# A change to a kernel

A Trainium2 kernel in raw Bass. Each change is traced through the code before it is run; then its result is given, and at the end why.

## The inputs

From the reference program:

~~~python
kernel_name = 'mk_flamingo_gated_d1_seqx_r2_3d3e7c'
~~~

The reference program's inputs, by name, type and shape:

~~~text
x: float32 [8, 224, 1024]
ctx_2048: float32 [8, 750, 1024]
g_xattn: float32 [1]
g_ffn: float32 [1]
L0_xattn_Wq: float32 [1024, 1024]
L0_xattn_Wk: float32 [1024, 1024]
L0_xattn_Wv: float32 [1024, 1024]
L0_ffn_w1: float32 [2816, 1024]
L0_ffn_w2: float32 [2816, 1024]
L0_ffn_w3: float32 [1024, 2816]
~~~

## The kernel

This version passes the check below. Parts that the changes do not touch are left out, as marked.

~~~python
from contextlib import ExitStack
import concourse.bass as bass
from concourse import mybir
ALU = mybir.AluOpType
ACT = mybir.ActivationFunctionType
AX_X = mybir.AxisListType.X
F32 = mybir.dt.float32
F32R = mybir.dt.float32r
F16 = mybir.dt.float16
BF16 = mybir.dt.bfloat16
P = 128
B, S, D = 8, 224, 1024
SK = 750
NH, DH = 32, 32
F = 2816
KC = D // P
TOK = B * S
NT = TOK // P
KT, KW = 6, 125
G, HG = 4, 8
GC = HG * DH
U = G * B
NQ = 4 * KT
# ... lines 24 to 29 stand in the diff
FJ = F // P
CH = ((0, 512), (512, 512), (1024, 512), (1536, 256))
MP = 2 * P
NM = TOK // MP
# ... lines 34 to 38 left out
def wait(eng, sem, n):
    if not isinstance(n, int) or n > 0:
        eng.wait_ge(sem, n)
# ... lines 42 to 47 stand in the diff
    def sem(name):
        return top.enter_context(nc.semaphore(name))
    def sb(scope, name, shape, dt):
        return scope.enter_context(nc.sbuf_tensor(name, shape, dt))
    with top:
        ident = sb(top, "ident", [P, P], F32)
        identh = sb(top, "identh", [P, P], F16)
        ones = sb(top, "ones", [P, P], F32)
        mhalf = sb(top, "mhalf", [P, 16], F32)
        mone = sb(top, "mone", [P, HG], F32)
        lneps = sb(top, "lneps", [P, 1], F32)
        rmseps = sb(top, "rmseps", [P, 16], F32)
        gates = sb(top, "gates", [P, 2], F32)
        tanhs = sb(top, "tanhs", [P, 2], F32)
# ... lines 62 to 67 stand in the diff
            return v if dt == F32 else v.bitcast(dt)
        ab = ExitStack()
        wkraw = sb(ab, "wkraw", [P, KC, 512], F32)
        wkhi = sb(ab, "wkhi", [P, KC, 512], F32R)
        wklo = sb(ab, "wklo", [P, KC, 512], F32R)
        pa = ExitStack()
        wqraw = sb(pa, "wqraw", [P, 4, D], F32)
        wqhi = sb(pa, "wqhi", [P, KC, D], F32R)
        wqlo = sb(pa, "wqlo", [P, KC, D], F32R)
        xraw = sb(pa, "xraw", [P, 2, D], F32)
        xn = sb(pa, "xn", [P, D], F32)
        xhi = sb(pa, "xhi", [P, 2, D], F32R)
        xlo = sb(pa, "xlo", [P, 2, D], F32R)
# ... lines 81 to 108 left out
        krs = sb(pb, "krs", [P, HG], F32)
        oraw = sb(pb, "oraw", [P, 2, 2, HG, VW], F32)
        osum = sb(pb, "osum", [P, HG, DH], F32)
        oinv = sb(pb, "oinv", [P, HG], F32)
        oatt = sb(pb, "oatt", [P, 2, 2, HG, DH], F32)
# ... lines 114 to 132 stand in the diff
        sg = sb(pc, "sg", [P, 2, 512], F32)
        hf = sb(pc, "hf", [P, 2, 512], F32)
        hh = sb(pc, "hh", [P, 2, 2, 512], F16)
        pc.close()
        pd = ExitStack()
# ... lines 138 to 142 left out
        gates_in = sem("gates_in"); tanh_ready = sem("tanh_ready")
# ... lines 144 to 154 left out
        wk_in = sem("wk_in"); wkhi_ready = sem("wkhi_ready"); wklo_ready = sem("wklo_ready")
# ... lines 156 to 158 left out
        chi_ready = sem("chi_ready"); clo_ready = sem("clo_ready"); kv_ready = sem("kv_ready")
# ... lines 160 to 164 left out
        s_ready = sem("s_ready"); p_ready = sem("p_ready"); phi_ready = sem("phi_ready")
        plo_ready = sem("plo_ready"); pv_done = sem("pv_done"); o_ready = sem("o_ready")
        pool_step = sem("pool_step"); att_ready = sem("att_ready")
# ... lines 168 to 175 stand in the diff
        xnTh_ready = sem("xnTh_ready"); xnTl_ready = sem("xnTl_ready")
        w_in = [sem(f"w_in{i}") for i in range(2)]
        wneg_ready = sem("wneg_ready"); wquant_ready = sem("wquant_ready")
# ... lines 179 to 185 left out
        def tiles_of_x(eng, step):
            for i in range(2):
                step(i, i, False)
            with eng.Fori(1, NT // 2 - 1) as pair:
                for s in range(2):
                    step(pair * 2 + s, s, False)
            for i in (NT - 2, NT - 1):
                step(i, i % 2, i)
        def units(eng, unit, group=None):
# ... lines 195 to 212 stand in the diff
            return (k >= 2 or (k == 1 and r >= lag)) and k <= U or (k == U + 1 and r < lag)
        def behind(k, t, n):
# ... lines 215 to 220 stand in the diff
            for c in range(2):
                eng.wait_ge(q_saved[c], 32 * NT)
        def phase_b_over(eng):
            for s in range(2):
                eng.wait_ge(att_saved[s], 32 * (U // 2))
            eng.wait_ge(gall_ready, 1)
        block = top.enter_context(nc.Block())
        @block.sync
        def _(sp):
            sp.dma_start(gates[:, :], gates_d).then_inc(gates_in, 16)
            for i in range(2):
                sp.dma_start(xraw[:, i, :], x_d[i, :, :]).then_inc(x_in[i], 16)
            for kc in range(KC):
                if kc >= 4:
                    sp.wait_ge(wqlo_ready, kc - 3)
                sp.dma_start(wqraw[:, kc % 4, :], wq_d[:, kc, :]).then_inc(wq_in[kc % 4], 16)
            sp.dma_start(wkraw[:, :, :], wkv_d[0, :, :, :]).then_inc(wk_in, 16)
            def save_q(h, i, c):
                sp.wait_ge(qTa_ready, h + 1)
                sp.wait_ge(qTb_ready, h + 1)
                for g in range(2):
                    sp.dma_start(qst_d[2 * c + g, :, :, bass.ds(i * P, P)],
                                 qTs[:, c, HG * g:HG * g + HG, :]).then_inc(q_saved[c], 16)
            def step_a(i, par, last):
                if not last:
                    sp.wait_ge(xn_ready, i + 1)
                    sp.dma_start(xraw[:, par, :], x_d[i + 2, :, :]).then_inc(x_in[par], 16)
# ... lines 248 to 254 left out
            def load_ctx(T, slot, idx):
                wait(sp, clo_ready, T - 2)
                sp.dma_start(craw[:, slot, :, :], ctx_d[idx, :, :, :]).then_inc(ctx_in[slot], 16)
            def save_att(a, par):
                sp.wait_ge(att_ready, 2 * a + 2)
                for qt, n in enumerate(QROWS):
# ... lines 261 to 267 stand in the diff
                        if t == KT - 1:
                            if k >= 2:
# ... lines 270 to 275 stand in the diff
                            sp.dma_start(gbuf[:, par, :, :], wffn_d[u, :, :, :]).then_inc(gw_in[par], 16)
                if k == U:
# ... lines 278 to 332 stand in the diff
                    sp.dma_start(hid_d[:, j, :, c0:c0 + n], hh[:, c % 2, :, 0:n]).then_inc(hid_saved[c % 2], 16)
            with sp.Fori(1, FJ // 2) as pair:
                for s in range(2):
                    sp.wait_ge(wquant_ready, pair * 6 + (3 * s - 3))
                    load_w(pair, s)
                    save_hid(pair * 2 + (s - 2), s)
            for s in range(2):
# ... lines 340 to 346 stand in the diff
                sp.dma_start(x1b[:, tt, :], x1_d[bass.ds(m * MP + tt * P, P), :]).then_inc(x1_in[tt], 16)
            def save_out(m, tt):
                sp.wait_ge(ob_ready, m * 2 + tt + 1)
                sp.dma_start(out_d[bass.ds(m * MP + tt * P, P), :], ob[:, tt, :]).then_inc(out_saved[tt], 16)
# ... lines 351 to 371 left out
        def _(pool):
# ... lines 373 to 407 left out
            def k_rstd(T):
                pool.wait_ge(kss_ready, T + 1)
                wait(pool, krs_ready, T)
# ... lines 411 to 413 left out
                wait(pool, khat_ready, T)
                pool.tensor_tensor(krs[0:KW, :], kms[0:KW, :], mhalf[0:KW, 0:HG], ALU.pow
                                   ).then_inc(krs_ready, 1)
            o_step = sem("o_step")
# ... lines 418 to 424 stand in the diff
                wait(pool, att_ready, a * 2 + qt)
                pool.tensor_tensor(osum[0:n, :, :], o[:, :, 0:DH], o[:, :, 2 * DH:3 * DH], ALU.add
                                   ).then_inc(o_step, 1)
                pool.wait_ge(o_step, done + 1)
                pool.tensor_tensor(osum[0:n, :, :], osum[0:n, :, :], o[:, :, DH:2 * DH], ALU.add
# ... lines 430 to 458 stand in the diff
            act.activation(tanhs[:, :], gates[:, :], ACT.Tanh).then_inc(tanh_ready, 1)
            def x_high(i, par):
                act.wait_ge(xT_ready, i + 1)
                wait(act, q_ready, 2 * (i - 1))
                act.activation(xhi[:, par, :], ps[:, 0:2, :].rearrange("p b n -> p (b n)"), ACT.Copy
                               ).then_inc(xhi_ready, 1)
            x_high(0, 0)
            for kc in range(KC):
                act.wait_ge(wq_in[kc % 4], 16 * (kc // 4 + 1))
                act.activation(wqhi[:, kc, :], wqraw[:, kc % 4, :], ACT.Copy).then_inc(wqhi_ready, 1)
            def w_high(g):
                act.wait_ge(wk_in, g * 16 + 16)
                if not isinstance(g, int):
                    act.wait_ge(kv_ready, g * (B * KT))
                for kc in range(KC):
                    act.activation(wkhi[:, kc, :], wkraw[:, kc, :], ACT.Copy).then_inc(wkhi_ready, 1)
# ... lines 475 to 486 left out
            def half_out(h, i, c):
# ... lines 488 to 490 left out
                act.activation(qTs[:, c, 0:8, :], bank(4 + 2 * c, F16).rearrange("p (h n) -> p h n", n=P),
                               ACT.Copy).then_inc(qTa_ready, 1)
            def step_a(i, par, last):
                first = isinstance(i, int) and i == 0
                for c in range(2):
# ... lines 496 to 499 left out
                    if not first:
                        half_out(h - 2, i - 1, c)
                    half_high(h, c)
            tiles_of_x(act, step_a)
            for c in range(2):
# ... lines 505 to 519 stand in the diff
                    pt = (par * KT + t - 1) % 2
                    vt = (t - 1) % KT
                    vp = par if t >= 1 else 1 - par
                    def value_high():
                        wait(act, pv_done, (u - 1) * NQ - 2 if t == 1 else (u - 1) * NQ if t > 1
                             else (u - 2) * NQ)
                        act.activation(val[0:KW, vp, vt, :, DH:2 * DH],
                                       bank(pt)[0:KW, GC:2 * GC].rearrange("p (h d) -> p h d", d=DH),
                                       ACT.Copy).then_inc(v1_ready, 1)
                    if j == 0 and behind(k, t, 1):
                        act.wait_ge(kv_ready, Tb + 1)
                        wait(act, kss_ready, Tb)
# ... lines 532 to 550 left out
                    if r % 6 == 2 and attends(k, r, 14):
# ... lines 552 to 556 left out
                        for qt, n in enumerate(QROWS):
                            c0 = 2 * VW * qt
                            act.activation(oraw[0:n, op, qt, 2 * pr:2 * pr + 2, :],
                                           bank(6 + pr % 2)[0:n, c0:c0 + 2 * VW].rearrange(
                                               "p (h d) -> p h d", d=VW), ACT.Copy).then_inc(o_ready, 1)
# ... lines 562 to 570 left out
                    if attends(k, r, SHIFT):
# ... lines 572 to 575 left out
                            act.wait_ge(plo_ready, R - 5)
                        act.activation(pf[0:KW, e % 6, :], bank(3 + e % 3)[0:KW, 0:2 * S], ACT.Exp,
# ... lines 578 to 606 stand in the diff
                    act.wait_ge(hf_ready, m + 1)
                    if not (first and c < 2):
                        act.wait_ge(hid_saved[c % 2], j * 32 + 16 * (c // 2))
                    act.activation(hh[:, c % 2, 0, 0:n], hf[:, c % 2, 0:n], ACT.Copy).then_inc(hh_ready, 1)
# ... lines 611 to 614 left out
        def _(dve):
            def x_norm(i, par):
                dve.wait_ge(x_in[par], (i - par) * 8 + 16)
                wait(dve, mv_ready, i)
                wait(dve, xn_ready, i - 1)
                for c in range(2):
                    dve.bn_stats(bst[:, c, :], xraw[:, par, 512 * c:512 * c + 512])
                dve.drain()
                dve.bn_aggr(bag[:, par, :], bst[:, :, :]).then_inc(mv_ready, 1)
# ... lines 624 to 662 left out
            def step_a(i, par, last):
                first = isinstance(i, int) and i == 0
# ... lines 665 to 682 left out
            def w_low(g):
                for kc in range(KC):
                    dve.wait_ge(wkhi_ready, g * KC + (kc + 1))
                    dve.tensor_tensor(wklo[:, kc, :], wkraw[:, kc, :], wkhi[:, kc, :].bitcast(F32),
                                      ALU.subtract).then_inc(wklo_ready, 1)
# ... lines 688 to 702 stand in the diff
                    pt = (par * KT + t - 1) % 2
                    vt = (t - 1) % KT
                    vp = par if t >= 1 else 1 - par
                    if j == 0 and behind(k, t, 2):
                        dve.wait_ge(khi_ready, Tb)
                        dve.tensor_tensor(knat[0:KW, 1 - pt, :, 2:4, :],
                                          khat[0:KW, :, :].unsqueeze(2).to_broadcast([KW, HG, 2, DH]),
                                          knat[0:KW, 1 - pt, :, 0:2, :], ALU.subtract).then_inc(klo_ready, 1)
                    if j == 0 and behind(k, t, 1):
                        dve.wait_ge(ksq_ready, Tb + 1)
                        wait(dve, krs_ready, Tb)
                        dve.tensor_reduce(kss[0:KW, :], ksq[0:KW, :, :], AX_X, ALU.add).then_inc(kss_ready, 1)
# ... lines 715 to 751 left out
                    if attends(k, r, SHIFT + 1):
                        e = r - SHIFT - 1
                        dve.wait_ge(phi_ready, (u - 1) * NQ + e + 1)
# ... lines 755 to 760 stand in the diff
                              ).then_inc(gmat_ready, 1)
            dve.wait_ge(gall_ready, 1)
            dve.tensor_scalar(thr[:, 0, :], bank(0)[:, 0:3], 1.0 / (F * D), Q_EPS, ALU.mult, ALU.add
                              ).then_inc(thr_step, 1)
            dve.wait_ge(thr_step, 1)
            dve.tensor_scalar(thr[:, 1, :], thr[:, 0, :], 0.5, None, ALU.mult).then_inc(thr_step, 1)
            dve.tensor_scalar(thr[:, 2, :], thr[:, 0, :], -0.5, None, ALU.mult).then_inc(thr_step, 1)
# ... lines 768 to 812 stand in the diff
                    n = j * 3 + m
                    wait(dve, wquant_ready, n)
                    dve.tensor_scalar(wneg[:, :], wraw[:, s, m, :], thr[:, 2, m:m + 1], None, ALU.is_lt
                                      ).then_inc(wneg_ready, 1)
                    dve.wait_ge(wneg_ready, n + 1)
                    if m < 2:
                        if m == 0:
# ... lines 820 to 825 stand in the diff
                                             ).then_inc(wquant_ready, 1)
# ... lines 827 to 832 stand in the diff
                    dve.tensor_tensor(hf[:, c % 2, 0:n], bank(2 + c % 2)[:, 0:n], sg[:, c % 2, 0:n], ALU.mult
                                      ).then_inc(hf_ready, 1)
# ... lines 835 to 843 stand in the diff
                quantise(pair * 2 + 1, pair, 1)
                hidden(pair * 2, False)
            hidden(FJ - 1, False)
            def result(m, par, first):
                for tt in range(2):
# ... lines 849 to 853 left out
                    dve.scalar_tensor_tensor(out=ob[:, tt, :], in0=ps[:, b0:b0 + 2, :].rearrange("p b n -> p (b n)"),
                                             scalar=tanhs[:, 1:2], in1=x1b[:, tt, :], op0=ALU.mult,
                                             op1=ALU.add).then_inc(ob_ready, 1)
# ... lines 857 to 861 left out
        def _(pe):
            pe.wait_ge(consts_ready, 7)
            def x_transpose(i):
                pe.wait_ge(xn_ready, i + 1)
                wait(pe, xlo_ready, i)
                for kc in range(KC):
                    mm = pe.transpose(ps[:, kc // 4, (kc % 4) * P:(kc % 4) * P + P],
                                      xn[:, kc * P:kc * P + P], ident[:, :])
                mm.then_inc(xT_ready, 1)
            def q_half(h, i, par, c, first):
                pe.wait_ge(xlo_ready, i + 1)
                wait(pe, qhat_ready, h - 1)
                for kc in range(KC):
# ... lines 875 to 877 left out
                    for n, (a, w) in enumerate(((xhi, wqhi), (xhi, wqlo), (xlo, wqhi))):
                        mm = pe.matmul(bank(2 + c), a[:, par, kc * P:kc * P + P], w[:, kc, cols],
                                       start=(kc == 0 and n == 0), stop=(kc == KC - 1 and n == 2))
                mm.then_inc(q_ready, 1)
            def q_stack(h, c):
                pe.wait_ge(qlo_ready, h + 1)
                wait(pe, qTa_ready, h - 1)
                wait(pe, qTb_ready, h - 1)
                for n in range(16):
                    b = 4 + 2 * c + n // 8
                    mm = pe.transpose(bank(b, F16)[:, (n % 8) * P:(n % 8) * P + P],
                                      qnat[:, c, n, :, :].rearrange("p a d -> p (a d)"), identh[:, :])
                mm.then_inc(qT_ready, 1)
            x_transpose(0)
            def step_a(i, par, last):
                first = isinstance(i, int) and i == 0
                for c in range(2):
# ... lines 895 to 897 left out
                    if c == 0 and (not last or last == NT - 2):
                        x_transpose(i + 1)
            tiles_of_x(pe, step_a)
            for c in range(2):
# ... lines 902 to 908 stand in the diff
                    pt = (par * KT + t) % 2
                    if projects(k):
                        if j == 0:
                            pe.wait_ge(clo_ready, T + 1)
                            if k >= 1 or t >= 2:
# ... lines 914 to 920 stand in the diff
                                               start=(kc == 0 and n == 0), stop=(kc == KC - 1 and n == 2))
                        if j == 3:
                            mm.then_inc(kv_ready, 1)
                    if attends(k, r, SHIFT):
# ... lines 925 to 928 left out
                        if e in (0, 1, 2):
                            pe.wait_ge(kst_ready, (u - 1) * KT + 2 * c + 2)
# ... lines 931 to 934 left out
                        for n in range(2):
                            kt = 2 * c + n
                            mm = pe.matmul(bank(3 + e % 3)[0:KW, S * n:S * n + S],
# ... lines 938 to 940 left out
                    if attends(k, r, SHIFT + LAG):
# ... lines 942 to 946 left out
                        pair = hd // 2
# ... lines 948 to 952 left out
                        for qt, nq in enumerate(QROWS):
                            c0 = 2 * VW * qt + VW * (hd % 2)
                            o = bank(6 + pair % 2)
                            for n in range(2):
                                kt = 2 * c + n
                                q = slice(P * qt, P * qt + nq)
                                mm = pe.matmul(o[0:nq, c0:c0 + VW], phi[0:KW, sl, n, q], val[0:KW, ap, kt, hd, :],
                                               start=(e % 6 == 0 and qt == 0 and n == 0), stop=False,
                                               skip_group_check=True)
                                mm = pe.matmul(o[0:nq, c0 + DH:c0 + VW], plo[0:KW, sl, n, q],
                                               val[0:KW, ap, kt, hd, DH:VW], start=False,
                                               stop=(e % 6 == 5 and n == 1), skip_group_check=True)
                        mm.then_inc(pv_done, 1)
                    if j == 1 and behind(k, t, 2):
                        pn = pt
                        pe.wait_ge(klo_ready, T - 1)
                        wait(pe, kst_ready, T - 2)
                        for h in range(HG):
                            mm = pe.transpose(bank(2, F16)[:, h * P:h * P + KW],
                                              knat[0:KW, pn, h, :, :].rearrange("p a d -> p (a d)"),
                                              identh[0:KW, 0:KW])
                        mm.then_inc(kT_ready, 1)
            units(pe, unit_b)
# ... lines 976 to 996 stand in the diff
                pe.wait_ge(wquant_ready, j * 3 + 2)
                for c, (c0, n) in enumerate(CH):
                    if first:
                        pe.wait_ge(xnTh_ready, -(-(c0 + n) // LT))
                        pe.wait_ge(xnTl_ready, -(-(c0 + n) // LT))
                    if not (first and c < 2):
                        pe.wait_ge(hf_ready, j * 4 + c - 1)
                    for m in range(2):
                        o = bank(2 * m + c % 2)[:, 0:n]
                        for kc in range(KC):
# ... lines 1007 to 1013 stand in the diff
                for s in range(2):
                    hidden(pair * 2 + s, s, False)
            pe.wait_ge(wquant_ready, 3 * FJ)
            pe.wait_ge(hf_ready, 4 * FJ)
            def result(m, par, first):
                pe.wait_ge(hid_in[par], (m - par) * 8 + 16)
                for tt in range(2):
                    if not first:
                        pe.wait_ge(ob_ready, m * 2 + tt - 3)
                    for c in range(2):
                        for j in range(FJ):
                            for part in range(2):
                                mm = pe.matmul(bank(4 * par + 2 * tt + c),
# ... lines 1027 to 1029 left out
                    mm.then_inc(y_ready, 1)
# ... lines 1031 to 1062 left out
~~~

## The check

Each version is built for the chip and then run in the instruction-level simulator with its race detector on. The run must end, and the outputs must be finite and agree with the reference within bounds. A version can fail by a data race, a semaphore race, a deadlock, NaN or inf, wrong values, a read of memory that it has not written, or a refusal by the build. The simulator fills memory that was never written with NaN and refuses most reads of bytes that still belong to an earlier tile.

## Change 1, to the kernel above

~~~diff
--- before.py
+++ after.py
@@ -24,6 +24,7 @@
 VW = 3 * DH + 1
 SHIFT = 5
 LAG = 3
+LNLAG = 4
 QROWS = (P, S - P)
 LT = 112
 NL = TOK // LT
@@ -42,6 +43,7 @@
 def flamingo_kernel(nc, x_d, ctx_d, wq_d, wkv_d, wffn_d, gates_d, out_d):
     qst_d = nc.dram_tensor("q_stacks", [G, P, HG, TOK], F16, kind="Internal").ap()
     att_d = nc.dram_tensor("attention", [U, S, GC], F32, kind="Internal").ap()
+    cn_d = nc.dram_tensor("x1_normalised", [TOK, 2, D], F16, kind="Internal").ap()
     x1_d = nc.dram_tensor("x_after_attention", [TOK, D], F32, kind="Internal").ap()
     hid_d = nc.dram_tensor("hidden", [P, FJ, 2, TOK], F16, kind="Internal").ap()
     top = ExitStack()
@@ -62,6 +64,10 @@
         gsum = sb(top, "gsum", [P, 2 * WPAIRS], F32)
         gmat = sb(top, "gmat", [P, 3], F32)
         thr = sb(top, "thr", [P, 3, 3], F32)
+        cst = sb(top, "cst", [LT, 2, 6], F32)
+        cag = sb(top, "cag", [LT, 4, 2], F32)
+        cve = sb(top, "cve", [LT, 1], F32)
+        crs = sb(top, "crs", [LT, 4, 1], F32)
         ps = top.enter_context(nc.psum_tensor("ps", [P, 8, 512], F32))
         def bank(b, dt=F32):
             v = ps[:, b, :]
@@ -114,19 +120,19 @@
         gbuf = sb(pb, "gbuf", [P, 2, 2, D], F32)
         pb.close()
         ab.close()
+        def ln_slot_memory(scope, n):
+            return (sb(scope, f"cx{n}", [LT, D], F32), sb(scope, f"ca{n}", [LT, D], F32),
+                    sb(scope, f"cn{n}", [LT, 2, D], F16))
+        ln_mem = {2: ln_slot_memory(top, 2), 3: ln_slot_memory(top, 3)}
+        early = ExitStack()
+        ln_mem[1] = ln_slot_memory(early, 1)
+        ln_mem[0] = ln_slot_memory(early, 0)
+        early.close()
         w3q = sb(top, "w3q", [P, FJ, D], BF16)
         pc = ExitStack()
         xnTh = sb(pc, "xnTh", [P, KC, TOK], F16)
         xnTl = sb(pc, "xnTl", [P, KC, TOK], F16)
-        cx = sb(pc, "cx", [LT, 2, D], F32)
-        ca = sb(pc, "ca", [LT, 2, D], F32)
-        cn = sb(pc, "cn", [LT, 2, D], F32)
-        cnh = sb(pc, "cnh", [LT, 2, D], F16)
-        cnl = sb(pc, "cnl", [LT, 2, D], F16)
-        cst = sb(pc, "cst", [LT, 2, 6], F32)
-        cag = sb(pc, "cag", [LT, 2, 2], F32)
-        cve = sb(pc, "cve", [LT, 1], F32)
-        crs = sb(pc, "crs", [LT, 2, 1], F32)
+        stage = sb(pc, "stage", [LT, 4, 2, D], F16)
         wraw = sb(pc, "wraw", [P, 2, 3, D], F32)
         wneg = sb(pc, "wneg", [P, D], BF16)
         w12q = sb(pc, "w12q", [P, 2, 2, KC, P], BF16)
@@ -168,8 +174,9 @@
         att_saved = [sem(f"att_saved{i}") for i in range(2)]
         gsum_ready = sem("gsum_ready"); gmat_ready = sem("gmat_ready")
         gall_ready = sem("gall_ready"); thr_step = sem("thr_step")
-        lx_in = [sem(f"lx_in{i}") for i in range(2)]
-        x1_ready = sem("x1_ready"); x1_saved = [sem(f"x1_saved{i}") for i in range(2)]
+        lx_in = [sem(f"lx_in{i}") for i in range(4)]
+        x1_ready = sem("x1_ready"); ln_saved = [sem(f"ln_saved{i}") for i in range(4)]
+        stage_in = [sem(f"stage_in{i}") for i in range(4)]
         lmv_ready = sem("lmv_ready"); lve_ready = sem("lve_ready")
         lrs_ready = sem("lrs_ready"); cn_ready = sem("cn_ready"); cnh_ready = sem("cnh_ready")
         cnl_ready = sem("cnl_ready"); cnT_ready = sem("cnT_ready")
@@ -195,18 +202,25 @@
             if group:
                 group(0)
             for u in range(4):
-                unit(u, u % 2, min(u, 2), u, 0)
+                unit(u, u % 2, min(u, 2), u, 0, False)
             with eng.Fori(2, B // 2) as pair:
                 for s in range(2):
-                    unit(pair * 2 + s, s, 2, pair * 2 + s, 0)
-            with eng.Fori(1, G) as g:
+                    unit(pair * 2 + s, s, 2, pair * 2 + s, 0, False)
+            with eng.Fori(1, G - 1) as g:
                 if group:
                     group(g)
                 with eng.Fori(0, B // 2) as pair:
                     for s in range(2):
-                        unit(g * B + pair * 2 + s, s, 2, pair * 2 + s, g)
-            unit(U, 0, U, None, None)
-            unit(U + 1, 1, U + 1, None, None)
+                        unit(g * B + pair * 2 + s, s, 2, pair * 2 + s, g, False)
+            if group:
+                group(G - 1)
+            with eng.Fori(0, LNLAG // 2) as pair:
+                for s in range(2):
+                    unit((G - 1) * B + pair * 2 + s, s, 2, pair * 2 + s, G - 1, False)
+            for b in range(LNLAG, B):
+                unit((G - 1) * B + b, b % 2, 2, b, G - 1, True)
+            unit(U, 0, U, None, None, False)
+            unit(U + 1, 1, U + 1, None, None, False)
         def projects(k):
             return k < U
         def attends(k, r, lag):
@@ -215,6 +229,20 @@
             if k == 0:
                 return t >= n
             return k < U or (k == U and t < n)
+        LN_FIRST = {8: 0, 9: 1, 10: 2, 11: 3, 12: 6, 13: 7}
+        def ln_tiles(u, k, t, ln, stage):
+            after = {"add": 0, "stats": 1, "norm": 2, "low": 2 if ln else 3}[stage]
+            if ln:
+                i = 2 * (u - (G - 1) * B - LNLAG)
+                return [i + h for h in range(2) if t - 3 * h == after]
+            return [i for i, n in LN_FIRST.items() if k >= U and n == (k - U) * KT + t - after]
+        def ln_slot(i):
+            return 0 if i < 8 else i % 4
+        def ln_uses(i):
+            return i if i < 8 else (8 if i % 4 == 0 else 0) + (i - 8) // 4
+        X_TRANSPOSED = ((0, 1, 2, 3, 4, 5, 6), (7, 8), (9, 10), (11, 12), (13,), (14, 15), (), ())
+        X_OUT = (range(0, 9), range(9, 13), range(13, 16), ())
+        LN_LATE = ((14, 15), (), (), ())
         def phase_a_over(eng):
             eng.wait_ge(qTa_ready, 2 * NT)
             eng.wait_ge(qTb_ready, 2 * NT)
@@ -261,7 +289,27 @@
                     sp.dma_start(att_d[a, qt * P:qt * P + n, :],
                                  oatt[0:n, par, qt, :, :].rearrange("p h d -> p (h d)")
                                  ).then_inc(att_saved[par], 16)
-            def unit_b(u, par, k, b, g):
+            def ln_load(i):
+                s, b = ln_slot(i), i // 2
+                if i < 8:
+                    sp.wait_ge(wklo_ready, KC * G)
+                else:
+                    sp.wait_ge(kv_ready, KT * U)
+                sp.wait_ge(att_saved[b % 2], 32 * (((G - 1) * B + b) // 2 + 1))
+                wait(sp, ln_saved[s], 32 * ln_uses(i))
+                cx, ca, _ = ln_mem[s]
+                sp.dma_start(cx[:, :], x_d.rearrange("i p d -> (i p) d")[i * LT:i * LT + LT, :]
+                             ).then_inc(lx_in[s], 16)
+                for g in range(G):
+                    r0 = LT * (i % 2)
+                    sp.dma_start(ca[:, GC * g:GC * g + GC], att_d[g * B + b, r0:r0 + LT, :]).then_inc(lx_in[s], 16)
+            def ln_save(i):
+                s = ln_slot(i)
+                _, ca, cn = ln_mem[s]
+                sp.wait_ge(cnl_ready, i + 1)
+                sp.dma_start(x1_d[i * LT:i * LT + LT, :], ca[:, :]).then_inc(ln_saved[s], 16)
+                sp.dma_start(cn_d[i * LT:i * LT + LT, :, :], cn[:, :, :]).then_inc(ln_saved[s], 16)
+            def unit_b(u, par, k, b, g, ln):
                 if projects(k):
                     for t in range(KT):
                         load_ctx(u * KT + t, (par * KT + t) % 3, b * KT + t)
@@ -270,6 +318,13 @@
                                 sp.wait_ge(s_ready, (u - 1) * NQ)
                             sp.dma_start(qT[:, par, :, :],
                                          qst_d[g, :, :, bass.ds(b * S, S)]).then_inc(q_in[par], 16)
+                        if t == 1 and k >= 2 and not (isinstance(u, int) and u == 2):
+                            save_att(u - 3, 1 - par)
+                        if ln and t in (1, 4):
+                            i = 2 * (b - LNLAG) + t // 4
+                            if i:
+                                ln_save(i - 1)
+                            ln_load(i)
                         if t == 2:
                             if k >= 2:
                                 sp.wait_ge(gsum_ready, u * 2 - 2)
@@ -278,55 +333,65 @@
                     load_ctx(U * KT, 0, 0)
                     sp.wait_ge(gsum_ready, 2 * U - 2)
                     sp.dma_start(gbuf[:, 0, :, :], wffn_d[U, :, :, :]).then_inc(gw_in[0], 16)
-                if k >= 2:
-                    save_att(u - 2, par)
+                if k == U:
+                    save_att(U - 3, 1)
+                    ln_save(7)
+                    for i in range(8, 12):
+                        ln_load(i)
+                    ln_save(8)
+                    ln_save(9)
+                    save_att(U - 2, 0)
+                    for i in range(12, 14):
+                        ln_load(i)
+                    ln_save(10)
+                    ln_save(11)
+                if k == U + 1:
+                    save_att(U - 1, 1)
+                    for i in range(14, 16):
+                        ln_load(i)
+                    ln_save(12)
+                    ln_save(13)
             def prefetch_w(g):
                 sp.wait_ge(wklo_ready, KC * g)
                 sp.dma_start(wkraw[:, :, :], wkv_d[g, :, :, :]).then_inc(wk_in, 16)
-            unit_b(0, 0, 0, 0, 0)
+            unit_b(0, 0, 0, 0, 0, False)
             prefetch_w(1)
             for u in range(1, 4):
-                unit_b(u, u % 2, min(u, 2), u, 0)
+                unit_b(u, u % 2, min(u, 2), u, 0, False)
             with sp.Fori(2, B // 2) as pair:
                 for s in range(2):
-                    unit_b(pair * 2 + s, s, 2, pair * 2 + s, 0)
+                    unit_b(pair * 2 + s, s, 2, pair * 2 + s, 0, False)
             with sp.Fori(1, G - 1) as g:
                 for s in range(2):
-                    unit_b(g * B + s, s, 2, s, g)
+                    unit_b(g * B + s, s, 2, s, g, False)
                 prefetch_w(g + 1)
                 with sp.Fori(1, B // 2) as pair:
                     for s in range(2):
-                        unit_b(g * B + pair * 2 + s, s, 2, pair * 2 + s, g)
-            with sp.Fori(0, B // 2) as pair:
+                        unit_b(g * B + pair * 2 + s, s, 2, pair * 2 + s, g, False)
+            with sp.Fori(0, LNLAG // 2) as pair:
                 for s in range(2):
-                    unit_b((G - 1) * B + pair * 2 + s, s, 2, pair * 2 + s, G - 1)
-            unit_b(U, 0, U, None, None)
-            unit_b(U + 1, 1, U + 1, None, None)
+                    unit_b((G - 1) * B + pair * 2 + s, s, 2, pair * 2 + s, G - 1, False)
+            for b in range(LNLAG, B):
+                unit_b((G - 1) * B + b, b % 2, 2, b, G - 1, True)
+            unit_b(U, 0, U, None, None, False)
+            unit_b(U + 1, 1, U + 1, None, None, False)
             phase_b_over(sp)
-            def load_l(i, s, b):
-                sp.dma_start(cx[:, s, :], x_d.rearrange("i p d -> (i p) d")[bass.ds(i * LT, LT), :]
-                             ).then_inc(lx_in[s], 16)
-                for g in range(G):
-                    sp.dma_start(ca[:, s, GC * g:GC * g + GC],
-                                 att_d[g * B + b, LT * s:LT * s + LT, :]).then_inc(lx_in[s], 16)
-            def save_x1(i, s):
-                sp.wait_ge(x1_ready, i + 1)
-                sp.dma_start(x1_d[bass.ds(i * LT, LT), :], ca[:, s, :]).then_inc(x1_saved[s], 16)
-            for s in range(2):
-                load_l(s, s, 0)
-            with sp.Fori(1, B) as b:
-                for s in range(2):
-                    save_x1(b * 2 + (s - 2), s)
-                    sp.wait_ge(x1_saved[s], b * 16)
-                    sp.wait_ge(cn_ready, b * 2 + (s - 1))
-                    load_l(b * 2 + s, s, b)
-            for s in range(2):
-                save_x1(NL - 2 + s, s)
             def load_w(j, s):
                 for m in range(3):
                     sp.dma_start(wraw[:, s, m, :], wffn_d[m * (FJ // 2) + j, :, s, :]).then_inc(w_in[s], 16)
+            def load_stage(i):
+                s = ln_slot(i)
+                sp.wait_ge(ln_saved[s], 32 * (ln_uses(i) + 1))
+                wait(sp, cnT_ready, i - 3)
+                sp.dma_start(stage[:, i % 4, :, :], cn_d[i * LT:i * LT + LT, :, :]).then_inc(stage_in[i % 4], 16)
+            for i in range(4):
+                load_stage(i)
             for s in range(2):
                 load_w(0, s)
+            for i in range(4, NL):
+                if i in (10, 12):
+                    ln_save(14 if i == 10 else 15)
+                load_stage(i)
             def save_hid(j, s):
                 for c, (c0, n) in enumerate(CH):
                     sp.wait_ge(hl_ready, j * 4 + (c + 1))
@@ -340,7 +405,6 @@
                 save_hid(FJ - 2 + s, s)
             for s in range(2):
                 sp.wait_ge(hid_saved[s], 32 * FJ)
-                sp.wait_ge(x1_saved[s], 16 * B)
             def load_hid(m, par):
                 sp.dma_start(hid[:, par, :, :, :], hid_d[:, :, :, bass.ds(m * MP, MP)]).then_inc(hid_in[par], 16)
             def load_x1(m, tt):
@@ -418,7 +482,7 @@
             def attend_out(a, par, qt):
                 n = QROWS[qt]
                 o = oraw[0:n, par, qt, :, :]
-                done = a * 6 + 3 * qt
+                done = a * 8 + 4 * qt
                 if qt == 0:
                     pool.wait_ge(o_ready, a * 8 + 8)
                     wait(pool, att_saved[par], (a - par) * 16)
@@ -430,29 +494,48 @@
                                    ).then_inc(o_step, 1)
                 pool.tensor_tensor(oinv[0:n, :], o[:, :, 3 * DH], mone[0:n, :], ALU.pow).then_inc(o_step, 1)
                 pool.wait_ge(o_step, done + 3)
+                pool.tensor_tensor(oinv[0:n, :], oinv[0:n, :], tanhs[0:n, 0:1].to_broadcast([n, HG]), ALU.mult
+                                   ).then_inc(o_step, 1)
+                pool.wait_ge(o_step, done + 4)
                 pool.tensor_tensor(oatt[0:n, par, qt, :, :], osum[0:n, :, :],
                                    oinv[0:n, :].unsqueeze(2).to_broadcast([n, HG, DH]), ALU.mult
                                    ).then_inc(att_ready, 1)
-            def unit_b(u, par, k, b, g):
+            def ln_add(i):
+                s = ln_slot(i)
+                cx, ca, _ = ln_mem[s]
+                pool.wait_ge(lx_in[s], 80 * (ln_uses(i) + 1))
+                pool.tensor_tensor(ca[:, :], ca[:, :], cx[:, :], ALU.add).then_inc(x1_ready, 1)
+            def ln_rstd(i):
+                s = ln_slot(i)
+                pool.wait_ge(lmv_ready, i + 1)
+                wait(pool, lrs_ready, i)
+                pool.tensor_tensor(cve[:, :], cag[:, s, 1:2], lneps[0:LT, :], ALU.add).then_inc(lve_ready, 1)
+                pool.wait_ge(lve_ready, i + 1)
+                pool.tensor_tensor(crs[:, s, :], cve[:, :], mhalf[0:LT, 0:1], ALU.pow).then_inc(lrs_ready, 1)
+            def ln_low(i):
+                cx, _, cn = ln_mem[ln_slot(i)]
+                pool.wait_ge(cnh_ready, i + 1)
+                pool.tensor_tensor(cn[:, 1, :], cx[:, :], cn[:, 0, :], ALU.subtract).then_inc(cnl_ready, 1)
+            def unit_b(u, par, k, b, g, ln):
                 for t in range(KT):
                     if behind(k, t, 1):
                         k_rstd(u * KT + (t - 1))
                     if k >= 2 and t in (3, 4):
                         attend_out(u - 2, par, t - 3)
+                    for i in ln_tiles(u, k, t, ln, "low"):
+                        ln_low(i)
+                    for i in ln_tiles(u, k, t, ln, "add"):
+                        ln_add(i)
+                    for i in ln_tiles(u, k, t, ln, "stats"):
+                        ln_rstd(i)
+            pool.wait_ge(tanh_ready, 1)
             units(pool, unit_b)
-            phase_b_over(pool)
-            def l_rstd(i, s):
-                pool.wait_ge(lmv_ready, i + 1)
-                wait(pool, lrs_ready, i)
-                pool.tensor_tensor(cve[:, :], cag[:, s, 1:2], lneps[0:LT, :], ALU.add).then_inc(lve_ready, 1)
-                pool.wait_ge(lve_ready, i + 1)
-                wait(pool, cn_ready, i - 1)
-                pool.tensor_tensor(crs[:, s, :], cve[:, :], mhalf[0:LT, 0:1], ALU.pow).then_inc(lrs_ready, 1)
-            for s in range(2):
-                l_rstd(s, s)
-            with pool.Fori(1, B) as b:
-                for s in range(2):
-                    l_rstd(b * 2 + s, s)
+            for i in (14, 15):
+                ln_add(i)
+            for i in (14, 15):
+                ln_rstd(i)
+            for i in (14, 15):
+                ln_low(i)
         @block.scalar
         def _(act):
             act.wait_ge(gates_in, 16)
@@ -505,15 +588,19 @@
                 half_out(2 * NT - 2 + c, NT - 1, c)
             w_high(0)
             phase_a_over(act)
+            def ln_high(i):
+                cx, _, cn = ln_mem[ln_slot(i)]
+                act.wait_ge(cn_ready, i + 1)
+                act.activation(cn[:, 0, :], cx[:, :], ACT.Copy).then_inc(cnh_ready, 1)
             def ctx_high(T, par, slot, use):
                 act.wait_ge(ctx_in[slot], use)
                 wait(act, kv_ready, T - 1)
                 act.activation(chi[:, par, :, :], craw[:, slot, :, :], ACT.Copy).then_inc(chi_ready, 1)
             ctx_high(0, 0, 0, 16)
             def group_b(g):
-                if not isinstance(g, int):
+                if not (isinstance(g, int) and g == 0):
                     w_high(g)
-            def unit_b(u, par, k, b, g):
+            def unit_b(u, par, k, b, g, ln):
                 for r in range(NQ):
                     t, j = r // 4, r % 4
                     Tb = u * KT + (t - 1)
@@ -578,29 +665,24 @@
                                        bias=LN128, scale=SCALE).then_inc(p_ready, 1)
                     if j == 1 and t == 1 and behind(k, t, 1):
                         value_high()
+                    if j == 1:
+                        for i in ln_tiles(u, k, t, ln, "norm"):
+                            ln_high(i)
             units(act, unit_b, group_b)
             phase_b_over(act)
-            def l_high(i, s):
-                act.wait_ge(cn_ready, i + 1)
-                if not isinstance(i, int):
-                    act.wait_ge(cnT_ready, i - 1)
-                act.activation(cnh[:, s, :], cn[:, s, :], ACT.Copy).then_inc(cnh_ready, 1)
-            def l_out(i, s):
+            def x_out(i):
                 act.wait_ge(cnT_ready, i + 1)
-                act.activation(xnTh[:, :, bass.ds(i * LT, LT)],
-                               bank(4 + 2 * s, F16).rearrange("p (k n) -> p k n", n=P)[:, :, 0:LT], ACT.Copy
-                               ).then_inc(xnTh_ready, 1)
-            for s in range(2):
-                l_high(s, s)
-            with act.Fori(1, B) as b:
-                for s in range(2):
-                    l_out(b * 2 + (s - 2), s)
-                    l_high(b * 2 + s, s)
-            for s in range(2):
-                l_out(NL - 2 + s, s)
+                act.activation(xnTh[:, :, i * LT:i * LT + LT],
+                               bank(4 + 2 * (i % 2), F16).rearrange("p (k n) -> p k n", n=P)[:, :, 0:LT],
+                               ACT.Copy).then_inc(xnTh_ready, 1)
             def hidden(j, first):
                 for c, (c0, n) in enumerate(CH):
                     m = j * 4 + c
+                    if first:
+                        for i in X_OUT[c]:
+                            x_out(i)
+                        for i in LN_LATE[c]:
+                            ln_high(i)
                     act.wait_ge(h_ready, m + 1)
                     wait(act, hf_ready, m - 1)
                     act.activation(sg[:, c % 2, 0:n], bank(c % 2)[:, 0:n], ACT.Sigmoid).then_inc(sg_ready, 1)
@@ -688,15 +770,30 @@
             w_low(0)
             phase_a_over(dve)
             dve.memset(val[:, :, :, :, 3 * DH:VW], 1.0).then_inc(v3_ready, 1)
+            def ln_stats(i):
+                s = ln_slot(i)
+                ca = ln_mem[s][1]
+                dve.wait_ge(x1_ready, i + 1)
+                wait(dve, lmv_ready, i)
+                for c in range(2):
+                    dve.bn_stats(cst[:, c, :], ca[:, 512 * c:512 * c + 512])
+                dve.drain()
+                dve.bn_aggr(cag[:, s, :], cst[:, :, :]).then_inc(lmv_ready, 1)
+            def ln_norm(i):
+                s = ln_slot(i)
+                cx, ca, _ = ln_mem[s]
+                dve.wait_ge(lrs_ready, i + 1)
+                dve.tensor_scalar(cx[:, :], ca[:, :], cag[:, s, 0:1], crs[:, s, :], ALU.subtract, ALU.mult
+                                  ).then_inc(cn_ready, 1)
             def ctx_low(T, par, slot):
                 dve.wait_ge(chi_ready, T + 1)
                 dve.tensor_tensor(clo[:, par, :, :], craw[:, slot, :, :], chi[:, par, :, :].bitcast(F32),
                                   ALU.subtract).then_inc(clo_ready, 1)
             ctx_low(0, 0, 0)
             def group_b(g):
-                if not isinstance(g, int):
+                if not (isinstance(g, int) and g == 0):
                     w_low(g)
-            def unit_b(u, par, k, b, g):
+            def unit_b(u, par, k, b, g, ln):
                 for r in range(NQ):
                     t, j = r // 4, r % 4
                     Tb = u * KT + (t - 1)
@@ -755,6 +852,11 @@
                         dve.tensor_tensor(plo[0:KW, e % 6, :, :],
                                           pf[0:KW, e % 6, :].rearrange("p (t n) -> p t n", t=2),
                                           phi[0:KW, e % 6, :, :], ALU.subtract).then_inc(plo_ready, 1)
+                    if j == 0:
+                        for i in ln_tiles(u, k, t, ln, "stats"):
+                            ln_stats(i)
+                        for i in ln_tiles(u, k, t, ln, "norm"):
+                            ln_norm(i)
             units(dve, unit_b, group_b)
             dve.wait_ge(gsum_ready, 2 * WPAIRS)
             dve.tensor_reduce(gmat[:, :], gsum[:, :].rearrange("p (m n) -> p m n", m=3), AX_X, ALU.add
@@ -768,45 +870,11 @@
             dve.wait_ge(thr_step, 3)
             dve.wait_ge(tanh_ready, 1)
             phase_b_over(dve)
-            def l_sum(i, s):
-                dve.wait_ge(lx_in[s], (i - s) * 40 + 80)
-                dve.scalar_tensor_tensor(out=ca[:, s, :], in0=ca[:, s, :], scalar=tanhs[0:LT, 0:1],
-                                         in1=cx[:, s, :], op0=ALU.mult, op1=ALU.add).then_inc(x1_ready, 1)
-                dve.wait_ge(x1_ready, i + 1)
-                wait(dve, lmv_ready, i)
-                wait(dve, cn_ready, i - 1)
-                for c in range(2):
-                    dve.bn_stats(cst[:, c, :], ca[:, s, 512 * c:512 * c + 512])
-                dve.drain()
-                dve.bn_aggr(cag[:, s, :], cst[:, :, :]).then_inc(lmv_ready, 1)
-            def l_norm(i, s):
-                dve.wait_ge(lrs_ready, i + 1)
-                if not isinstance(i, int):
-                    dve.wait_ge(cnl_ready, i - 1)
-                dve.tensor_scalar(cn[:, s, :], ca[:, s, :], cag[:, s, 0:1], crs[:, s, :], ALU.subtract,
-                                  ALU.mult).then_inc(cn_ready, 1)
-            def l_low(i, s):
-                dve.wait_ge(cnh_ready, i + 1)
-                if not isinstance(i, int):
-                    dve.wait_ge(cnT_ready, i - 1)
-                dve.tensor_tensor(cnl[:, s, :], cn[:, s, :], cnh[:, s, :], ALU.subtract).then_inc(cnl_ready, 1)
-            def l_out(i, s):
+            def x_out(i):
                 dve.wait_ge(cnT_ready, i + 1)
-                dve.tensor_copy(xnTl[:, :, bass.ds(i * LT, LT)],
-                                bank(5 + 2 * s, F16).rearrange("p (k n) -> p k n", n=P)[:, :, 0:LT]
+                dve.tensor_copy(xnTl[:, :, i * LT:i * LT + LT],
+                                bank(5 + 2 * (i % 2), F16).rearrange("p (k n) -> p k n", n=P)[:, :, 0:LT]
                                 ).then_inc(xnTl_ready, 1)
-            for s in range(2):
-                l_sum(s, s)
-                l_norm(s, s)
-                l_low(s, s)
-            with dve.Fori(1, B) as b:
-                for s in range(2):
-                    l_sum(b * 2 + s, s)
-                    l_out(b * 2 + (s - 2), s)
-                    l_norm(b * 2 + s, s)
-                    l_low(b * 2 + s, s)
-            for s in range(2):
-                l_out(NL - 2 + s, s)
             def quantise(j, pair, s):
                 dve.wait_ge(w_in[s], pair * 48 + 48)
                 for m in range(3):
@@ -820,6 +888,9 @@
                             wait(dve, h_ready, (j - 1) * 4)
                         dst = w12q[:, s, m, :, :].rearrange("p k n -> p (k n)")
                     else:
+                        if isinstance(j, int) and j == 0:
+                            for n in (12, 13):
+                                dve.wait_ge(ln_saved[ln_slot(n)], 32 * (ln_uses(n) + 1))
                         dst = w3q[:, j, :]
                     dve.scalar_tensor_tensor(out=dst, in0=wraw[:, s, m, :], scalar=thr[:, 1, m:m + 1],
                                              in1=wneg[:, :], op0=ALU.is_gt, op1=ALU.subtract
@@ -827,6 +898,9 @@
             def hidden(j, first):
                 for c, (c0, n) in enumerate(CH):
                     m = j * 4 + c
+                    if first and c:
+                        for i in X_OUT[c]:
+                            x_out(i)
                     dve.wait_ge(sg_ready, m + 1)
                     if not (first and c < 2):
                         dve.wait_ge(hl_ready, m - 1)
@@ -835,9 +909,19 @@
                     dve.wait_ge(hh_ready, m + 1)
                     dve.tensor_tensor(hh[:, c % 2, 1, 0:n], hf[:, c % 2, 0:n], hh[:, c % 2, 0, 0:n],
                                       ALU.subtract).then_inc(hl_ready, 1)
+            for i in X_OUT[0][:3]:
+                x_out(i)
+            ln_stats(14)
+            for i in X_OUT[0][3:5]:
+                x_out(i)
+            ln_stats(15)
+            ln_norm(14)
+            ln_norm(15)
             quantise(0, 0, 0)
+            for i in X_OUT[0][5:]:
+                x_out(i)
+            hidden(0, True)
             quantise(1, 0, 1)
-            hidden(0, True)
             with dve.Fori(1, FJ // 2) as pair:
                 quantise(pair * 2, pair, 0)
                 hidden(pair * 2 - 1, False)
@@ -902,7 +986,7 @@
                 q_stack(2 * NT - 2 + c, c)
             phase_a_over(pe)
             pe.wait_ge(v3_ready, 1)
-            def unit_b(u, par, k, b, g):
+            def unit_b(u, par, k, b, g, ln):
                 for r in range(NQ):
                     t, j = r // 4, r % 4
                     T = u * KT + t
@@ -914,7 +998,7 @@
                                 wait(pe, khat_ready, T - 1)
                                 wait(pe, vres_ready, T - 1)
                         for kc in (2 * j, 2 * j + 1):
-                            if t == 0 and par == 0 and (k == 0 or not isinstance(g, int)):
+                            if t == 0 and par == 0 and (k == 0 or not (isinstance(g, int) and g == 0)) and not ln:
                                 pe.wait_ge(wklo_ready, g * KC + (kc + 1))
                             for n, (a, w) in enumerate(((chi, wkhi), (chi, wklo), (clo, wkhi))):
                                 mm = pe.matmul(bank(pt)[0:KW, :], a[:, pt, kc, :], w[:, kc, :],
@@ -976,21 +1060,17 @@
             pe.wait_ge(gmat_ready, 1)
             pe.matmul(bank(0)[:, 0:3], ones[:, :], gmat[:, :], start=True, stop=True).then_inc(gall_ready, 1)
             phase_b_over(pe)
-            def l_transpose(i, s):
-                pe.wait_ge(cnl_ready, i + 1)
-                if not isinstance(i, int):
-                    pe.wait_ge(xnTh_ready, i - 1)
-                    pe.wait_ge(xnTl_ready, i - 1)
-                for part, src in enumerate((cnh, cnl)):
+            def x_transpose(i):
+                pe.wait_ge(stage_in[i % 4], 16 * (i // 4 + 1))
+                wait(pe, xnTh_ready, i - 1)
+                wait(pe, xnTl_ready, i - 1)
+                for part in range(2):
                     for kc in range(KC):
-                        mm = pe.transpose(bank(4 + 2 * s + part, F16)[:, kc * P:kc * P + LT],
-                                          src[:, s, kc * P:kc * P + P], identh[0:LT, 0:LT])
+                        mm = pe.transpose(bank(4 + 2 * (i % 2) + part, F16)[:, kc * P:kc * P + LT],
+                                          stage[:, i % 4, part, kc * P:kc * P + P], identh[0:LT, 0:LT])
                 mm.then_inc(cnT_ready, 1)
-            for s in range(2):
-                l_transpose(s, s)
-            with pe.Fori(1, B) as b:
-                for s in range(2):
-                    l_transpose(b * 2 + s, s)
+            for i in X_TRANSPOSED[0]:
+                x_transpose(i)
             def hidden(j, s, first):
                 if first:
                     pe.wait_ge(thr_step, 3)
@@ -1007,7 +1087,14 @@
                             for part, xt in enumerate((xnTh, xnTl)):
                                 mm = pe.matmul(o, w12q[:, s, m, kc, :], xt[:, kc, c0:c0 + n],
                                                start=(kc == 0 and part == 0), stop=(kc == KC - 1 and part == 1))
+                        if m == 0 and first:
+                            if True:
+                                for i in X_TRANSPOSED[2 * c + 1]:
+                                    x_transpose(i)
                     mm.then_inc(h_ready, 1)
+                    if first and c < 3:
+                        for i in X_TRANSPOSED[2 * c + 2]:
+                            x_transpose(i)
             hidden(0, 0, True)
             hidden(1, 1, False)
             with pe.Fori(1, FJ // 2) as pair:
~~~

### Trace

1. The diff, in order.
- `LNLAG`, and DRAM `cn_d`.
- `cst`, `cag`, `cve` and `crs` move to `top`.
- After `ab.close()`, slots `ln_mem` 2 and 3 (`top`), then 1 and 0 (`early`) are allocated; `w3q` follows. `stage` replaces `cx` to `cnl` in `pc`.
- Semaphores: four each of `lx_in`, `ln_saved`, `stage_in`.
- `units` unrolls b=4..7 of the last group with `ln=True`.
- `ln_tiles`, `ln_slot`, `ln_uses` and the X tables are added.
- sp: `ln_load`, `ln_save`, a later `save_att`, `load_stage`.
- pool: four steps per `attend_out`, and the LN adds.
- act and dve: LN steps inside phase B, `x_out` inside the first `hidden`.
- pe: transposes read `stage`.

2. Unit numbering. G=4, B=8, U=32: the `ln` units are u=28..31, with i=0,1 / 2,3 / 4,5 / 6,7. `save_att(u - 3, 1 - par)` runs at t=1, so u=27 saves 24 and u=31 saves 28; the tail saves 29, 30, 31 on parities 1, 0, 1. The first call, at u=3, saves 0. Each unit is saved once. For i=0, `32 * ((24 + 0) // 2 + 1)` = 416: even units 0..24 are 13 saves of 32, which is 416. Enough, and met by u=27.

3. Does `oatt` get overwritten before its save? `attend_out(a)` waits `(a - par) * 16`, all earlier saves of that parity. `save_att(a - 2)` stands at unit a+1 t=1 in sp and `attend_out(a)` at unit a+2 t=3 in pool. The wait covers the buffer and sp reaches the save earlier.

4. `o_step`: with `done = a * 8 + 4 * qt`, each qt makes four increments (add, add, pow, mult by tanh), and the last wait is `done + 4`. Two qt make 8 per unit. `pool.wait_ge(tanh_ready, 1)` precedes `units`. These counts agree.

5. Slot counts. `ln_slot(i)` is 0 for i<8 and i%4 after. `ln_uses`: 8→8, 12→9, 9→0, 13→1, 10→0, 14→1, 11→0, 15→1. A load brings 16 + 4×16 = 80 to `lx_in[s]` and `ln_add` waits `80 * (uses + 1)`. A save brings 32, and the next load waits `32 * ln_uses(i)`. Reuse within a slot is ordered.

6. Where do the slots lie? `ab` takes `wkraw`, `wkhi`, `wklo` in that order, each 8×512×4 = 16384 B: offsets 0..16383, 16384..32767, 32768..49151 from the base of `ab`. `pb.close()` and `ab.close()` come before the slots, so the freed range is reused from that base. One slot is `cx` 4096 + `ca` 4096 + `cn` 2×1024×2 = 4096, or 12288 B.
The dict makes slot 2 first (0..12287), slot 3 (12288..24575), then slot 1 (24576..36863), then slot 0 (36864..49151). The small tensors added to `top` come before `ab` and shift both sets alike. Filling the range from the other end would keep the same correspondence: first with first.

7. Which tensors do the slots share? Slots 2 and 3 share `wkraw` and half of `wkhi`. Slot 1 shares the second half of `wkhi` and the first 4 KiB of `wklo`. Slot 0 shares `wklo` from its byte 4096 on: `cx` covers kc 2 and 3 (2048 B per kc), `ca` kc 4 and 5, `cn` kc 6 and 7, on partitions 0..111.

8. Is slot 0 loaded only after `wklo` is dead? For i<8 the load waits are `sp.wait_ge(wklo_ready, KC * G)` = 32, the `att_saved` count, and `ln_saved`. `wklo_ready` = 32 says that DVE has finished writing the last group's `wklo`, so `wkraw` has no more readers. It says nothing about PE readers of `wklo`.
The reader is `((chi, wkhi), (chi, wklo), (clo, wkhi))`, run under `projects(k)` for every u<32. Units 24..31 all use the group-3 `wklo`; nothing rewrites it after u=24.

9. Run of u=28. At t=1 sp waits `clo_ready` ≥ 28×6+1−2 = 167 in `load_ctx`, saves unit 25, then calls `ln_load(0)`. `wklo_ready` reached 32 around u=24; `att_saved[0]` ≥ 416 comes from unit 24's save. The DMAs into `cx0` and `ca0` then start. PE at u=28 still has t=1..5 to project, and u=29..31 wholly: at j=1 it reads `wklo` kc 2 and 3, at j=2 kc 4 and 5.
Does any other wait hold the DMA back until these reads finish? `kv_ready` ≥ KT·U = 192 stands only in the `else` branch, i≥8. The `clo_ready` and `att_ready` chains reach only around u=28 and earlier. Nothing waits on the later matmuls, and PE waits on nothing from sp about `cx0`: its `wklo_ready` wait was met already and is skipped for `ln`.

10. Consequence. The DMA write of `cx0`, and later DVE's `ln_norm` and ACT's `ln_high` writes into slot 0, touch bytes that PE reads as `wklo` in the same stretch, with no ordering in either direction. The Trainium skill's overview says the engines run in parallel and synchronise only through semaphores, and calls unsynchronised concurrent access a hazard. With sixty-odd matmul reads per context tile still to come, the overlap is present on every schedule. Values would be spoilt too: `wklo` would hold activations rather than small residues, and these would enter k and v.

11. Other places. Slots 1 to 3 are loaded from i=8 on after `kv_ready` 192, when all projections are done, so their overlap with `wkhi` and `wklo` closes. `w3q` (45056 B) covers slots 1 and 0; its first write waits `ln_saved` of tiles 12 and 13, and slots 2 and 3 lie outside it.
`stage` reload waits `cnT_ready` ≥ i−3, so transpose i−4 is finished; its data is ordered by `ln_saved`. `x1_d` readers come after all `load_stage` waits, which cover both DMAs of each save.
Space: the phase-C set is about 190464 B plus small constants, below 208 KiB by some 20 KiB.
GpSimd operands are all SBUF, and the transposes keep F16 into F16 views of banks 4 to 7.

12. Weighing. The bookkeeping of semaphores is consistent, so a hang or semaphore race is not the expected end. The certain fault is slot 0 on live `wklo` during u=28..31. Wrong values would follow, but the race detector meets the unordered accesses first. The forecast is a data race, with an SBUF DMA write against PE reads.

Verdict before the run: it fails with a data race (chance of passing: 6 in 100).

### Result

The version failed with a data race.

~~~text
RaceCondition: Single-core race (core 0)
WRITE(cx0) without proper synchronization with prior op READ(wklo) which is PE instruction #12944, but this WRITE is only synchronized with PE instructions through #12846. The current op is SDMA packets on HWDGE queue of SP (qSPDynamicHW) engines 0,1,2,3,4,5,6,7,8,9,10,11,12,13,14,15 (#361 on engine 0).
Prior Instruction I-16531 :  PE Matmult out=[dt.float32@ps_set+512:[[4096, 125], [1, 512]]] in=[dt.float32r@wklo_set+1024:[[4096, 128], [1, 512]], dt.float32r@chi_set+1250:[[2000, 128], [1, 125]]] start_tensor_calc=False stop_tensor_calc=False tile_size=(128, 128) tile_position=(0, 0) 
Current Instruction I-1012 :  SP DMACopy wait:S[att_saved0]>=416 out=[dt.float32@cx0_set:[[1024, 112], [1, 1024]]] in=[dt.float32@in_x_set:[[1024, 112], [1, 1024]]] queue=qSPDynamicHW mode=Copy oob_is_err=True cce_op=AluOpType.bypass single_packet=False ant_dge_precooked=True  update:S[lx_in0]+=16
~~~

## Trying a fix

Steps 8 to 10 found this: the DMA into `cx0` is ordered only through PE #12846, while #12944 reads `wklo_set+1024`, kc 2. Tiles 0 to 7 need memory dead after `wklo_ready` 32: slot 2, wholly inside `wkraw`. Moving their slot keeps their early start.

~~~diff
--- before.py
+++ after.py
@@ -238,7 +238,7 @@
             return [i for i, n in LN_FIRST.items() if k >= U and n == (k - U) * KT + t - after]
         def ln_slot(i):
-            return 0 if i < 8 else i % 4
+            return 2 if i < 8 else i % 4
         def ln_uses(i):
-            return i if i < 8 else (8 if i % 4 == 0 else 0) + (i - 8) // 4
+            return i if i < 8 else (8 if i % 4 == 2 else 0) + (i - 8) // 4
         X_TRANSPOSED = ((0, 1, 2, 3, 4, 5, 6), (7, 8), (9, 10), (11, 12), (13,), (14, 15), (), ())
         X_OUT = (range(0, 9), range(9, 13), range(13, 16), ())
~~~

Slot 2 lies in `wkraw`, whose last readers finish before `wklo_ready` 32; slots 0, 1 and 3 now start after `kv_ready` 192. Tiles 10 and 14 get uses 8 and 9, tiles 8 and 12 uses 0 and 1, and each awaited save is issued earlier. `w3q` still waits for tiles 12 and 13, and space is unchanged. The risk is a fault in the unrolled tail or the first `hidden`, which this race hid; a pass is likelier. Chance of passing: 76 in 100.

The patched version passed the check.

The pass confirms that `wklo_ready` covers a load over `wkraw`, and that the recounted uses hold in simulation; a chip run was not made. It cures the fault, and the early tiles keep their overlap with phase B. `w_high(G - 1)` gets an int, so its `kv_ready` wait is skipped; the order then rests on other waits, not all of them on printed lines, and the passing run reported no race there.

## Why change 1 failed

The deciding rule, in the code and the message: a write must be ordered, directly or through other waits, after the last reads of the bytes that it replaces, and a producer's count alone does not speak for a later reader. Before the change `cx` was loaded only after `phase_b_over(sp)`, when no projection was left. The Trainium skill's overview says engines synchronise only through semaphores, so a chip could project k and v with overwritten weights.

The trace in hindsight. Steps 6 to 9 decided it: the byte layout, the `wklo_ready` wait and the run of u=28.

Step 10 is false in "sixty-odd matmul reads per context tile": a tile has 8 × 3 = 24 matmuls, 8 of which read `wklo` and 2 of those kc 2 and 3, under `cx0`. Step 9's "Nothing waits on the later matmuls" is too wide: ACT has `act.wait_ge(kv_ready, Tb + 1)`. What holds is that none of the waits of `ln_load(0)` does.

"PE waits on nothing from sp about `cx0`" (step 9) and "no ordering in either direction" (step 10) are too wide as well. Pool waits `lx_in` in `ln_add(0)` before it raises `krs_ready` for the first tile of u=28, DVE waits for that count before its later `klo_ready`, and PE waits for that at t=3. PE's reads after this wait come after the `cx0` load, and after `ln_norm(0)` has written over it, and take what stands there in place of `wklo`. The missing order is that of the write behind earlier reads.

Step 1 is too wide for "act and dve": DVE runs `x_out` for tiles 0 to 8 before its first `hidden`, and on both engines the LN steps of tiles 14 and 15 follow `phase_b_over`.

The failing run stopped before it reached slot reuse and the i≥8 loads. The patched version ran through both, with slot 2 in place of slot 0 for tiles 0 to 7, and passed. Wrong values, which step 12 expected to follow, were not seen in a run, since the race ended the failing one.

To carry over. When new buffers reuse freed memory while old readers still run, lay out the bytes slot by slot and check that each first write is ordered, directly or through other waits, after the last reads that any engine makes of the tensor beneath it, and not only after that tensor's producer.
